# A change to a kernel

A Trainium2 kernel in Tile for eight cores. Each change is traced through the code before it is run; then its result is given, and at the end why.

## The inputs

From the reference program:

~~~python
kernel_name = 'mk_recurrent_d1_jaxref_r4_74a9dc'
~~~

The reference program's inputs, by name, type and shape, before any split over the cores:

~~~text
L0_attn_x: bfloat16 [8, 512, 256]
L0_attn_Wq: bfloat16 [256, 256]
L0_attn_bq: bfloat16 [256]
L0_attn_Wdown: bfloat16 [256, 64]
L0_attn_bdown: bfloat16 [64]
L0_attn_Wup: bfloat16 [64, 512]
L0_attn_bup: bfloat16 [512]
L0_attn_Wout: bfloat16 [256, 256]
L0_attn_bout: bfloat16 [256]
L0_ffn_W_qkv: bfloat16 [256, 768]
L0_ffn_b_qkv: bfloat16 [768]
L0_ffn_W_gate: bfloat16 [256, 8]
L0_ffn_b_gate: bfloat16 [8]
L0_ffn_W_experts: bfloat16 [8, 256, 256]
L0_ffn_b_experts: bfloat16 [8, 256]
~~~

## The kernel

This version passes the check below.

~~~python
import ml_dtypes
import numpy as np
import concourse.bass as bass
import concourse.tile as tile
from concourse import mybir
from concourse.libnrt import (
    PhysicalAddress,
    get_dma_mask_from_physical,
    logical_to_physical_core_id,
)
_N_CORES = 8
F32 = mybir.dt.float32
BF16 = mybir.dt.bfloat16
ACTF = mybir.ActivationFunctionType
ALU = mybir.AluOpType
AX = mybir.AxisListType
ENG = mybir.EngineType
T, D, H, HD, E, DL = 512, 256, 16, 16, 8, 64
NT = T // 128
NG = 4
def input_shard_spec():
    return {"L0_attn_x": (("core_a", "core_b", "hbm"), None, None)}
def _view(t, off, dims):
    b = t[:] if not isinstance(t, bass.AP) else t
    return bass.AP(b.tensor, b.offset + off, [b.ap[0], *[list(d) for d in dims]])
def _route(arm):
    base = arm.logical - arm.logical % 8
    phys = lambda r: logical_to_physical_core_id(base + r, arm.node_id_4, trn_type="TRN2")
    dst = phys(0)
    masks = [get_dma_mask_from_physical(phys(r), dst) for r in range(8)]
    return arm.logical % 8, masks, PhysicalAddress.from_phys(dst, node_id=arm.node_id_4)
def kernel(tc: tile.TileContext, ins: dict, outs: list) -> None:
    nc = tc.nc
    ins = {k: v[tuple(slice(None) for _ in v.shape)] for k, v in ins.items()}
    x_in = ins["L0_attn_x"][0]
    out = outs[0][:, :, :]
    ident_d = nc.inline_tensor(np.eye(128, dtype=np.float32).astype(ml_dtypes.bfloat16), name="ident_c")
    ind_d = nc.inline_tensor(np.repeat(np.eye(8, dtype=np.float32), 16, axis=0).astype(ml_dtypes.bfloat16), name="ind_c")
    with (
        tc.tile_pool(name="const", bufs=1) as cp,
        tc.tile_pool(name="work", bufs=2) as wp,
        tc.tile_pool(name="pp", bufs=4) as pp,
        tc.tile_pool(name="dram", bufs=1, space=bass.MemoryType.DRAM) as dp,
    ):
        recv = cp.tile([128, 8, NT, D], BF16, name="recv")
        with tc.collective(
            replica_groups=[list(range(8))], shared_outs=[recv[:]], sems=NT + 1
        ) as cc:
            with tc.manual_schedule(engines={ENG.PE, ENG.SP}):
                _body(tc, nc, ins, x_in, out, ident_d, ind_d, cp, wp, pp, dp, recv, cc)
def _body(tc, nc, ins, x_in, out, ident_d, ind_d, cp, wp, pp, dp, recv, cc):
    scpool = [tc.tile_pool(name=f"sc{i}", bufs=1, space=bass.MemoryType.PSUM, reuse_waits="tile") for i in range(2)]
    scps = [scpool[0].__enter__()]
    pa = tc.tile_pool(name="pa", bufs=5, space=bass.MemoryType.PSUM)
    mp = pa.__enter__()
    x_sb = cp.tile([128, NT, D], BF16, name="x_sb")
    xv = x_in.rearrange("(t p) d -> p t d", p=128)
    nc.sync.dma_start(out=x_sb[:, 0:2, :], in_=xv[:, 0:2, :])
    nc.scalar.dma_start(out=x_sb[:, 2:4, :], in_=xv[:, 2:4, :])
    ident = cp.tile([128, 128], BF16, name="ident")
    nc.sync.dma_start(out=ident[:], in_=ident_d[:, :])
    wqkv = cp.tile([128, 2, 3 * D], BF16, name="wqkv")
    wqv = ins["L0_ffn_W_qkv"].rearrange("(k p) c -> p k c", p=128)
    nc.sync.dma_start(out=wqkv[:, 0, :], in_=wqv[:, 0, :])
    nc.scalar.dma_start(out=wqkv[:, 1, :], in_=wqv[:, 1, :])
    bqkv = cp.tile([1, 3 * D], BF16, name="bqkv")
    nc.scalar.dma_start(out=bqkv[:], in_=ins["L0_ffn_b_qkv"].unsqueeze(0))
    wg = cp.tile([128, 2, E], BF16, name="wg")
    nc.sync.dma_start(out=wg[:], in_=ins["L0_ffn_W_gate"].rearrange("(k p) c -> p k c", p=128))
    bg = cp.tile([128, E], BF16, name="bg")
    nc.sync.dma_start(out=bg[:], in_=ins["L0_ffn_b_gate"].unsqueeze(0).broadcast_to([128, E]))
    wdn = cp.tile([128, 2, DL], BF16, name="wdn")
    nc.sync.dma_start(out=wdn[:], in_=ins["L0_attn_Wdown"].rearrange("(k p) c -> p k c", p=128))
    bdn = cp.tile([1, DL], BF16, name="bdn")
    nc.sync.dma_start(out=bdn[:], in_=ins["L0_attn_bdown"].unsqueeze(0))
    wup = cp.tile([128, 2 * D], BF16, name="wup")
    nc.gpsimd.memset(wup[:], 0.0)
    nc.sync.dma_start(out=wup[0:DL, :], in_=ins["L0_attn_Wup"][:, :])
    nc.sync.dma_start(out=wup[DL:DL + 1, :], in_=ins["L0_attn_bup"].unsqueeze(0))
    wq = cp.tile([128, 2, D], BF16, name="wq")
    nc.sync.dma_start(out=wq[:], in_=ins["L0_attn_Wq"].rearrange("(k p) c -> p k c", p=128))
    bqb = cp.tile([128, D], BF16, name="bqb")
    nc.sync.dma_start(out=bqb[:], in_=ins["L0_attn_bq"].unsqueeze(0).broadcast_to([128, D]))
    we = cp.tile([128, 2, E, D], BF16, name="we")
    for k in range(2):
        nc.sync.dma_start(
            out=we[:, k, :, :],
            in_=ins["L0_ffn_W_experts"][:, k * 128:(k + 1) * 128, :].rearrange("e p f -> p e f"),
        )
    be = cp.tile([128, D], BF16, name="be")
    nc.gpsimd.memset(be[:], 0.0)
    nc.sync.dma_start(out=be[0:E, :], in_=ins["L0_ffn_b_experts"][:, :])
    nc.sync.dma_start(out=be[32:33, :], in_=ins["L0_ffn_b_qkv"][2 * D:3 * D].unsqueeze(0))
    wo = cp.tile([128, 2, D], BF16, name="wo")
    nc.sync.dma_start(out=wo[:], in_=ins["L0_attn_Wout"].rearrange("(k p) c -> p k c", p=128))
    bo = cp.tile([128, D], BF16, name="bo")
    nc.sync.dma_start(out=bo[:], in_=ins["L0_attn_bout"].unsqueeze(0).broadcast_to([128, D]))
    ones = cp.tile([1, 1], BF16, name="ones")
    nc.vector.memset(ones[:], 1.0)
    eps = cp.tile([128, 1], F32, name="eps")
    nc.vector.memset(eps[:], 1e-5)
    kbd = [cp.tile([128, T // 16, 128], BF16, name=f"kbd{i}") for i in range(2)]
    vbd = [cp.tile([128, T // 16, 128], BF16, name=f"vbd{i}") for i in range(2)]
    warm = cp.tile([128, 512], BF16, name="warm")
    nc.vector.memset(warm[:], 0.0)
    nc.vector.memset(kbd[0][:], 0.0)
    ind = cp.tile([128, 8], BF16, name="ind")
    nc.gpsimd.dma_start(out=ind[:], in_=ind_d[:, :])
    latT = cp.tile([128, T], BF16, name="latT")
    nc.gpsimd.memset(latT[DL:128, :], 0.0)
    nc.gpsimd.memset(latT[DL:DL + 1, :], 1.0)
    vF = cp.tile([128, NT, H, HD + 1], BF16, name="vF")
    nc.gpsimd.memset(vF[:, :, :, HD:HD + 1], 1.0)
    cT = cp.tile([128, T], BF16, name="cT")
    nc.gpsimd.memset(cT[:], 0.0)
    nc.gpsimd.memset(cT[32:33, :], 1.0)
    io = cp.tile([128, E], F32, name="io")
    for e in range(E):
        nc.gpsimd.memset(io[:, e:e + 1], float(e))
    for z in (vbd[0], kbd[1], vbd[1]):
        nc.gpsimd.memset(z[:], 0.0)
    wps = mp.tile([128, 512], F32, name="wps", tag="b")
    for _ in range(10):
        nc.tensor.matmul(wps[:], lhsT=warm[:, 0:128], rhs=warm[:], start=True, stop=True)
    st = cp.tile([128, NT, 6], F32, name="st")
    mv = cp.tile([128, NT, 2], F32, name="mv")
    sd = cp.tile([128, NT], F32, name="sd")
    rstd = cp.tile([128, NT], F32, name="rstd")
    xn = cp.tile([128, NT, D], BF16, name="xn")
    xnT = cp.tile([128, 2, T], BF16, name="xnT")
    nc.scalar.activation(out=sd[:, 0:1], in_=eps[:], func=ACTF.Sqrt)
    for hf in range(2):
        h2 = slice(2 * hf, 2 * hf + 2)
        for t in (2 * hf, 2 * hf + 1):
            nc.vector.bn_stats(out=st[:, t, :], in_=x_sb[:, t, :])
            nc.vector.bn_aggr(out=mv[:, t, :], in_=st[:, t, :])
        nc.scalar.activation(out=sd[:, h2], in_=mv[:, h2, 1], func=ACTF.Sqrt, bias=eps[:, 0:1])
    edum = cp.tile([128, 1], F32, name="edum")
    nc.scalar.activation(out=edum[:], in_=sd[:, 3:4], func=ACTF.Exp, scale=0.0)
    def ln(hf):
        h2 = slice(2 * hf, 2 * hf + 2)
        nc.vector.reciprocal(out=rstd[:, h2], in_=sd[:, h2])
        pt = mp.tile([128, 2, 512], BF16, name="pt", tag="b")
        for t in (2 * hf, 2 * hf + 1):
            nc.vector.tensor_scalar(
                out=xn[:, t, :], in0=x_sb[:, t, :], scalar1=mv[:, t, 0:1], scalar2=rstd[:, t:t + 1],
                op0=ALU.subtract, op1=ALU.mult,
            )
            for k in range(2):
                nc.tensor.transpose(
                    out=pt[:, k, (t % 2) * 128:(t % 2 + 1) * 128], in_=xn[:, t, k * 128:(k + 1) * 128],
                    identity=ident[:]
                )
        nc.vector.tensor_copy(out=xnT[:, :, hf * 256:hf * 256 + 256], in_=pt[:, :, 0:256])
    def head(g, j):
        o, b = divmod(g, 2)
        return 8 * b + 2 * j + o
    bF = cp.tile([128, 4], F32, name="bF")
    bd = cp.tile([DL, 1], F32, name="bd")
    def biases():
        pbq = mp.tile([128, 512], F32, name="pbq", tag="b")
        for b in range(2):
            for i in range(2):
                nc.tensor.matmul(pbq[:, 2 * b + i:2 * b + i + 1],
                                 lhsT=bqkv[0:1, i * D + 128 * b:i * D + 128 * b + 128], rhs=ones[0:1, 0:1],
                                 start=True, stop=True)
        nc.tensor.matmul(pbq[0:DL, 8:9], lhsT=bdn[0:1, :], rhs=ones[0:1, 0:1], start=True, stop=True)
        nc.vector.tensor_copy(out=bF[:], in_=pbq[:, 0:4])
        nc.vector.tensor_copy(out=bd[:], in_=pbq[0:DL, 8:9])
    qkF = [cp.tile([128, 2, T], BF16, name=f"qkF{g}") for g in range(NG)]
    def projF(b, lo, hi):
        cs = slice(lo, hi)
        for i in range(2):
            ps = mp.tile([128, 512], F32, name="ps", tag="b")
            for k in range(2):
                nc.tensor.matmul(ps[:, 0:hi - lo], lhsT=wqkv[:, k, i * D + 128 * b:i * D + 128 * b + 128],
                                 rhs=xnT[:, k, cs], start=(k == 0), stop=(k == 1))
            bias = bF[:, 2 * b + i:2 * b + i + 1]
            if i == 1:
                nc.scalar.activation(out=qkF[b][:, i, cs], in_=ps[:, 0:hi - lo], func=ACTF.Identity, bias=bias)
            else:
                nc.vector.tensor_scalar(out=qkF[b][:, i, cs], in0=ps[:, 0:hi - lo], scalar1=bias, scalar2=None,
                                        op0=ALU.add)
    def shift(b):
        nc.sync.dma_start(out=qkF[2 + b][0:112, :, :], in_=qkF[b][16:128, :, :])
    def projVF(t2):
        ps = mp.tile([128, 512], F32, name="ps", tag="b")
        for t in (2 * t2, 2 * t2 + 1):
            for k in range(2):
                nc.tensor.matmul(
                    ps[:, (t % 2) * D:(t % 2 + 1) * D], lhsT=xnT[:, k, t * 128:(t + 1) * 128],
                    rhs=wqkv[:, k, 2 * D:3 * D], start=(k == 0), stop=(k == 1),
                )
        nc.vector.tensor_copy(
            out=vF[:, 2 * t2:2 * t2 + 2, :, 0:HD], in_=ps[:].rearrange("p (t h d) -> p t h d", t=2, h=H)
        )
    moe_sb = cp.tile([128, NT, D], F32, name="moe_sb")
    s_sb = cp.tile([128, NT, D], F32, name="s_sb")
    acc = {}
    def scores(us, sc):
        for kt in range(NT):
            for i, (c, g, j) in enumerate(us):
                r = slice(32 * j, 32 * j + 16)
                nc.tensor.matmul(
                    sc[:, i, kt * 128:(kt + 1) * 128], lhsT=qkF[g][r, 1, kt * 128:(kt + 1) * 128],
                    rhs=qkF[g][r, 0, c * 128:(c + 1) * 128], start=True, stop=True,
                )
    def pvmul(us, p):
        for i, (c, g, j) in enumerate(us):
            if c not in acc:
                acc[c] = [accp.tile([128, H, HD + 1], F32, name="accF", tag="acc"), 0]
            a = acc[c][0]
            h = head(g, j)
            for kt in range(NT):
                nc.tensor.matmul(a[:, h, :], lhsT=p[:, i, kt * 128:(kt + 1) * 128], rhs=vF[:, kt, h, :],
                                 start=(kt == 0), stop=(kt == NT - 1))
            acc[c][1] += 1
            if c < NT - 1:
                if acc[c][1] == H:
                    fin1(c, 0, H)
            elif acc[c][1] == H // 2:
                fin1(c, 0, H // 2)
                fin2(c, 0, H // 2)
                store(c, 0, H // 2)
            elif acc[c][1] == H:
                fin1(c, H // 2, H)
                fin2(c, H // 2, H)
                store(c, H // 2, H)
    zs = [cp.tile([128, D], F32, name=f"z{c}") for c in range(NT)]
    ys = [cp.tile([128, D], BF16, name=f"y{c}") for c in range(NT)]
    def fin1(c, h0, h1):
        with tc.high_priority():
            a = acc[c][0]
            n = h1 - h0
            rec = wp.tile([128, H], F32, name="recF")
            nc.vector.reciprocal(out=rec[:, 0:n], in_=a[:, h0:h1, HD])
            nc.vector.tensor_tensor(
                out=zs[c][:, h0 * HD:h1 * HD].rearrange("p (h d) -> p h d", h=n), in0=a[:, h0:h1, 0:HD],
                in1=rec[:, 0:n].unsqueeze(2).broadcast_to([128, n, HD]), op=ALU.mult,
            )
    def fin2(c, h0=0, h1=H):
        cs = slice(h0 * HD, h1 * HD)
        n = (h1 - h0) * HD
        z, y = zs[c][:, cs], ys[c][:, cs]
        nc.vector.tensor_tensor(out=z, in0=z, in1=moe_sb[:, c, cs], op=ALU.add)
        th = wp.tile([128, D], F32, name="th")
        nc.scalar.activation(out=th[:, 0:n], in_=z, func=ACTF.Tanh, scale=0.5)
        u = wp.tile([128, D], F32, name="u")
        nc.vector.tensor_tensor(out=u[:, 0:n], in0=z, in1=s_sb[:, c, cs], op=ALU.mult)
        w = wp.tile([128, D], F32, name="w")
        nc.vector.scalar_tensor_tensor(out=w[:, 0:n], in0=th[:, 0:n], scalar=1.0, in1=u[:, 0:n], op0=ALU.add, op1=ALU.mult)
        nc.vector.tensor_tensor(out=y, in0=w[:, 0:n], in1=x_sb[:, c, cs], op=ALU.add)
        send(c, cs)
    def sem_of(c, cs):
        return cc.sems[c + (cs.start > 0)]
    def send(c, cs):
        for arm in tc.SwitchCoreId([ENG.Pool]):
            rank, masks, dst = _route(arm)
            cc.remote_dma(
                recv[:, rank, c, cs], ys[c][:, cs], remote_sem=sem_of(c, cs), pid=dst.pnc, routing_id=dst.rid,
                dma_engine_mask=masks[rank],
            )
    def store(c, h0=0, h1=H):
        cs = slice(h0 * HD, h1 * HD)
        ov = out.rearrange("r (c p) d -> c p r d", p=128)
        for arm in tc.SwitchCoreId([ENG.Pool, ENG.SP]):
            rank, masks, dst = _route(arm)
            if rank == 0:
                cc.wait_inc(sem_of(c, cs), sum(m.bit_count() for m in masks), acquire=[recv[:, :, c, cs]])
                nc.sync.dma_start(out=ov[c][:, :, cs], in_=recv[:, :, c, cs])
    NB = T // 8
    bo2 = cp.tile([128, D], F32, name="bo2")
    qd = cp.tile([128, NT, HD, H], BF16, name="qd")
    kd = cp.tile([128, NT, HD, H], BF16, name="kd")
    vn = cp.tile([128, NT, H, HD], BF16, name="vn")
    qD = dp.tile([T, D], BF16, name="qD")
    kD = dp.tile([T, D], BF16, name="kD")
    vD = dp.tile([T, D], BF16, name="vD")
    oD = dp.tile([T, D], BF16, name="oD")
    dD = dp.tile([T, H], F32, name="dD")
    qx = [cp.tile([128, NB // 2, H], BF16, name=f"qx{i}") for i in range(2)]
    def lat(hf):
        cs = slice(hf * 256, hf * 256 + 256)
        pl = mp.tile([128, 512], F32, name="pl", tag="b")
        for k in range(2):
            nc.tensor.matmul(pl[0:DL, 0:256], lhsT=wdn[:, k, :], rhs=xnT[:, k, cs], start=(k == 0), stop=(k == 1))
        nc.vector.tensor_scalar(out=latT[0:DL, cs], in0=pl[0:DL, 0:256], scalar1=bd[:, 0:1], scalar2=None, op0=ALU.add)
    def L_proj(t):
        ts_ = slice(t * 128, (t + 1) * 128)
        pk = mp.tile([128, 512], F32, name="pk", tag="b")
        nc.tensor.matmul(pk[:], lhsT=latT[:, ts_], rhs=wup[:], start=True, stop=True)
        pkv = pk[:].rearrange("p (g d) -> p g d", g=H)
        nc.scalar.copy(out=kd[:, t, :, :], in_=pkv[:, :, 0:16].rearrange("p g d -> p d g"))
        nc.scalar.copy(out=vn[:, t, :, :], in_=pkv[:, :, 16:32])
        pq = mp.tile([128, 512], F32, name="pq", tag="b")
        for k in range(2):
            nc.tensor.matmul(pq[:, 0:D], lhsT=xnT[:, k, ts_], rhs=wq[:, k, :], start=(k == 0), stop=(k == 1))
        nc.vector.tensor_tensor(
            out=qd[:, t, :, :], in0=pq[:, 0:D].rearrange("p (h d) -> p d h", h=H),
            in1=bqb[:].rearrange("p (h d) -> p d h", h=H), op=ALU.add,
        )
    def L_store(hf):
        rows, tt = slice(hf * 256, hf * 256 + 256), slice(2 * hf, 2 * hf + 2)
        for sb, dr in ((kd, kD), (vn, vD), (qd, qD)):
            nc.sync.dma_start(out=dr[rows, :].rearrange("(t p) c -> p t c", p=128),
                              in_=sb[:, tt, :, :].rearrange("p t a b -> p t (a b)"))
    def L_load(hf):
        rows = slice(hf * 256, hf * 256 + 256)
        for eng, dr, bd_ in ((nc.gpsimd, vD, vbd), (nc.sync, kD, kbd)):
            src = dr[rows, :].rearrange("(n t) (d g) -> t d n g", t=8, d=16)
            for t8 in range(8):
                eng.dma_start(out=bd_[hf][16 * t8:16 * t8 + 16, :, 16 * t8:16 * t8 + 16], in_=src[t8])
        nc.sync.dma_start(out=qx[hf][:], in_=qD[rows, :].rearrange("(n t) (d h) -> (t d) n h", t=8, d=16))
    et, dn = {}, {}
    def L_scores(hf, sc):
        for n in range(NB // 2):
            nc.tensor.matmul(sc[:, 0, n * H:(n + 1) * H], lhsT=kbd[hf][:, n, :], rhs=qx[hf][:, n, :], start=True, stop=True)
    def L_exp(hf, sc):
        et[hf] = wp.tile([128, NB // 2, H], BF16, name="et")
        nc.scalar.activation(out=et[hf][:].rearrange("p n h -> p (n h)"), in_=sc[:, 0, :], func=ACTF.Exp, scale=0.25)
    def L_pv(hf, sc):
        nc.tensor.matmul(sc[0:8, 1, :], lhsT=ind[:], rhs=et[hf][:].rearrange("p n h -> p (n h)"), start=True, stop=True)
        for n in range(NB // 2):
            nc.tensor.matmul(sc[:, 0, n * H:(n + 1) * H], lhsT=vbd[hf][:, n, :], rhs=et[hf][:, n, :], start=True, stop=True)
    def L_ev(hf, sc):
        rows = slice(hf * 256, hf * 256 + 256)
        dS = wp.tile([8, NB // 2, H], F32, name="dS")
        nc.vector.tensor_copy(out=dS[:].rearrange("p n h -> p (n h)"), in_=sc[0:8, 1, :])
        oS = wp.tile([128, NB // 2, H], BF16, name="oS")
        with tc.high_priority():
            nc.vector.tensor_copy(out=oS[:].rearrange("p n h -> p (n h)"), in_=sc[:, 0, :])
        nc.sync.dma_start(out=dD[rows, :].rearrange("(n t) h -> t n h", t=8), in_=dS[:])
        nc.sync.dma_start(out=oD[rows, :].rearrange("(n t) (d h) -> (t d) n h", t=8, d=16), in_=oS[:])
        dt_ = wp.tile([128, 2, H], F32, name="dt")
        nc.sync.dma_start(out=dt_[:], in_=dD[rows, :].rearrange("(t p) h -> p t h", p=128))
        ot = wp.tile([128, 2, HD, H], BF16, name="ot")
        nc.sync.dma_start(out=ot[:].rearrange("p t d h -> p t (d h)"), in_=oD[rows, :].rearrange("(t p) c -> p t c", p=128))
        dn[hf] = [dt_, ot]
    def L_tr(hf):
        dt_, ot = dn[hf]
        rc = wp.tile([128, 2, H], F32, name="rcL")
        nc.vector.reciprocal(out=rc[:], in_=dt_[:])
        o = wp.tile([128, 2, H, HD], BF16, name="oL")
        po = mp.tile([128, 2, 2, 256], BF16, name="po", tag="b")
        for i in range(2):
            nc.vector.tensor_tensor(out=o[:, i, :, :].rearrange("p h d -> p d h"), in0=ot[:, i, :, :],
                                    in1=rc[:, i, :].unsqueeze(1).broadcast_to([128, HD, H]), op=ALU.mult)
            for k in range(2):
                nc.tensor.transpose(out=po[:, i, k, 0:128], in_=_view(o, i * D + k * 128, [[1, 128]]), identity=ident[:])
        oT = wp.tile([128, 2, 2, 128], BF16, name="oT")
        nc.vector.tensor_copy(out=oT[:], in_=po[:, :, :, 0:128])
        dn[hf] = oT
    def L_out(hf):
        oT = dn[hf]
        pso = mp.tile([128, 2, D], F32, name="pso", tag="b")
        for i in range(2):
            for k in range(2):
                nc.tensor.matmul(pso[:, i, :], lhsT=oT[:, i, k, :], rhs=wo[:, k, :], start=(k == 0), stop=(k == 1))
        nc.vector.scalar_tensor_tensor(
            out=s_sb[:, 2 * hf:2 * hf + 2, :], in0=pso[:], scalar=0.5,
            in1=bo2[:].unsqueeze(1).broadcast_to([128, 2, D]), op0=ALU.mult, op1=ALU.add,
        )
    def gating1():
        pg = mp.tile([128, 512], F32, name="pg", tag="b")
        for t in range(NT):
            for k in range(2):
                nc.tensor.matmul(pg[:, t * E:(t + 1) * E], lhsT=xnT[:, k, t * 128:(t + 1) * 128],
                                 rhs=wg[:, k, :], start=(k == 0), stop=(k == 1))
        lg = cp.tile([128, NT, E], F32, name="lg")
        nc.vector.tensor_tensor(
            out=lg[:], in0=pg[:, 0:NT * E].rearrange("p (t e) -> p t e", t=NT),
            in1=bg[:].unsqueeze(1).broadcast_to([128, NT, E]), op=ALU.add,
        )
        m8 = cp.tile([128, NT, E], F32, name="m8")
        i8 = cp.tile([128, NT, E], mybir.dt.uint32, name="i8")
        for t in range(NT):
            nc.vector.max(out=m8[:, t, :], in_=lg[:, t, :])
            nc.vector.max_index(out=i8[:, t, :], in_max=m8[:, t, :], in_values=lg[:, t, :])
        idx = cp.tile([128, NT, 2], F32, name="idx")
        nc.vector.tensor_copy(out=idx[:], in_=i8[:, :, 0:2])
        dl = cp.tile([128, NT, E], F32, name="dl")
        nc.vector.tensor_tensor(out=dl[:], in0=lg[:], in1=m8[:, :, 0:1].broadcast_to([128, NT, E]), op=ALU.subtract)
        eg = cp.tile([128, NT, E], F32, name="eg")
        nc.scalar.activation(out=eg[:], in_=dl[:], func=ACTF.Exp)
        sg = cp.tile([128, NT], F32, name="sg")
        nc.vector.tensor_reduce(out=sg[:], in_=eg[:], axis=AX.X, op=ALU.add)
        rg = cp.tile([128, NT], F32, name="rg")
        nc.vector.reciprocal(out=rg[:], in_=sg[:])
        mk = cp.tile([128, NT, 2, E], F32, name="mk")
        iob = io[:].unsqueeze(1).broadcast_to([128, NT, E])
        for i in range(2):
            nc.vector.tensor_tensor(out=mk[:, :, i, :], in0=iob, in1=idx[:, :, i:i + 1].broadcast_to([128, NT, E]),
                                    op=ALU.is_equal)
        nc.vector.tensor_tensor(out=mk[:, :, 0, :], in0=mk[:, :, 0, :], in1=mk[:, :, 1, :], op=ALU.add)
        nc.vector.tensor_tensor(out=eg[:], in0=eg[:], in1=rg[:].unsqueeze(2).broadcast_to([128, NT, E]), op=ALU.mult)
        cb = cp.tile([128, NT, E], BF16, name="cb")
        nc.vector.tensor_tensor(out=cb[:], in0=eg[:], in1=mk[:, :, 0, :], op=ALU.mult)
        return cb
    def gating2(cb):
        pc = mp.tile([128, 1024], BF16, name="pc", tag="b")
        for t in range(NT):
            nc.tensor.transpose(out=pc[0:E, t * 128:(t + 1) * 128], in_=cb[:, t, :], identity=ident[:])
        nc.vector.tensor_copy(out=cT[0:E, :], in_=pc[0:E, 0:T])
        cd = dp.tile([E, T], BF16, name="cd")
        nc.sync.dma_start(out=cd[:], in_=cT[0:E, :])
        return cT, cd
    def gating3():
        cT, cd = st_moe["c"]
        for hf in range(2):
            cbc = cp.tile([128, E, 256], BF16, name=f"cbc{hf}")
            nc.sync.dma_start(
                out=cbc[:], in_=cd[:, hf * 256:hf * 256 + 256].unsqueeze(0).broadcast_to([128, E, 256])
            )
            st_moe["b", hf] = cbc
            st_moe["xs", hf] = cp.tile([128, E, 2, 256], BF16, name=f"xs{hf}")
    st_moe = {}
    def moe_xs(hf, e0):
        cbc, xs = st_moe["b", hf], st_moe["xs", hf]
        for e in range(e0, e0 + 4):
            nc.vector.tensor_tensor(
                out=xs[:, e, :, :], in0=xnT[:, :, hf * 256:hf * 256 + 256],
                in1=cbc[:, e, :].unsqueeze(1).broadcast_to([128, 2, 256]), op=ALU.mult
            )
    def moe_mm(t, part):
        cT, xs = st_moe["c"][0], st_moe["xs", t // 2]
        ts_ = slice(t * 128, (t + 1) * 128)
        if part == 0:
            st_moe[t] = mp.tile([128, 512], F32, name="pm", tag="b")
            nc.tensor.matmul(st_moe[t][:, 0:D], lhsT=cT[:, ts_], rhs=be[:], start=True, stop=False)
        pm = st_moe[t]
        for e in range(4 * part, 4 * part + 4):
            for k in range(2):
                nc.tensor.matmul(pm[:, 0:D], lhsT=xs[:, e, k, (t % 2) * 128:(t % 2) * 128 + 128], rhs=we[:, k, e, :],
                                 start=False, stop=(e == E - 1 and k == 1))
        if part == 1:
            nc.vector.tensor_copy(out=moe_sb[:, t, :], in_=pm[:, 0:D])
    units = [(c, g, j) for c in range(NT) for g in ((0, 1, 2, 3) if c < NT - 1 else (0, 2, 1, 3)) for j in range(4)]
    groups = [units[0:2]] + [units[i:i + 3] for i in range(2, 62, 3)] + [units[62:64]]
    items = [("F", u) for u in groups]
    for pos, it in ((6, ("A", 0)), (9, ("B", 0)), (11, ("A", 1)), (14, ("B", 1))):
        items.insert(pos, it)
    todo = {}
    def at(i, *fns):
        todo.setdefault(i, []).extend(fns)
    def gate2():
        st_moe["c"] = gating2(cb)
    at(0, lambda: L_store(1))
    at(0, lambda: gating3(), lambda: L_load(1))
    at(0, lambda: nc.gpsimd.tensor_scalar(out=bo2[:], in0=bo[:], scalar1=0.5, scalar2=None, op0=ALU.mult))
    for i in range(4):
        at(1 + i, lambda i=i: moe_xs(i // 2, 4 * (i % 2)))
    at(4, lambda: moe_mm(0, 0))
    at(5, lambda: moe_mm(0, 1))
    at(7, lambda: moe_mm(1, 0))
    at(8, lambda: moe_mm(1, 1))
    at(10, lambda: moe_mm(2, 0))
    at(12, lambda: moe_mm(2, 1))
    at(13, lambda: moe_mm(3, 0))
    at(15, lambda: moe_mm(3, 1))
    at(16, lambda: L_tr(0))
    at(17, lambda: L_out(0), lambda: fin2(0), lambda: fin2(1), lambda: store(0), lambda: store(1))
    at(19, lambda: L_tr(1))
    at(20, lambda: L_out(1))
    at(22, lambda: fin2(2), lambda: store(2))
    n = len(items)
    sct, pt = {}, {}
    def mm(i):
        kind, u = items[i]
        sct[i] = scps[i % 2].tile([128, 3, T], F32, name="scores", tag="sc")
        {"F": scores, "A": L_scores, "B": L_pv}[kind](u, sct[i])
    def act(i):
        kind, u = items[i]
        if kind == "F":
            m = len(u)
            pt[i] = pp.tile([128, 3, T], BF16, name="p")
            nc.scalar.activation(out=pt[i][:, 0:m, :], in_=sct[i][:, 0:m, :], func=ACTF.Exp, scale=0.25)
        else:
            (L_exp if kind == "A" else L_ev)(u, sct[i])
    ln(0)
    ln(1)
    biases()
    projF(0, 0, 256)
    lat(0)
    projF(0, 256, T)
    shift(0)
    cb = gating1()
    lat(1)
    L_proj(0)
    mm(0)
    act(0)
    L_proj(1)
    L_store(0)
    projF(1, 0, T)
    shift(1)
    projVF(0)
    projVF(1)
    L_proj(2)
    L_proj(3)
    gate2()
    L_load(0)
    pa.__exit__(None, None, None)
    scps.append(scpool[1].__enter__())
    with (
        tc.tile_pool(name="acc", bufs=1, space=bass.MemoryType.PSUM, reuse_waits="tile") as accp,
        tc.tile_pool(name="misc", bufs=1, space=bass.MemoryType.PSUM, reuse_waits="tile") as mp,
    ):
        for i in range(n):
            if i:
                act(i)
            if i + 1 < n:
                mm(i + 1)
            for fn in todo.get(i, ()):
                fn()
            if i and items[i - 1][0] == "F":
                pvmul(items[i - 1][1], pt[i - 1])
        pvmul(items[n - 1][1], pt[n - 1])
    for p in reversed(scpool):
        p.__exit__(None, None, None)
~~~

## The check

Each version is built for the chip and then run in the instruction-level simulator with its race detector on. The run must end, and the outputs must be finite and agree with the reference within bounds. A version can fail by a data race, a semaphore race, a deadlock, NaN or inf, wrong values, a read of memory that it has not written, or a refusal by the build. The simulator fills memory that was never written with NaN and refuses most reads of bytes that still belong to an earlier tile. Tile gives a tile its slot at its first write; tiles of one tag take their slots in the order in which the code first writes them, while other ready work may be reordered; a deadlock over slots is found when the kernel is built.

## Change 1, to the kernel above

~~~diff
--- before.py
+++ after.py
@@ -39,7 +39,7 @@
     with (
         tc.tile_pool(name="const", bufs=1) as cp,
         tc.tile_pool(name="work", bufs=2) as wp,
-        tc.tile_pool(name="pp", bufs=4) as pp,
+        tc.tile_pool(name="pp", bufs=5) as pp,
         tc.tile_pool(name="dram", bufs=1, space=bass.MemoryType.DRAM) as dp,
     ):
         recv = cp.tile([128, 8, NT, D], BF16, name="recv")
@@ -208,7 +208,7 @@
     def pvmul(us, p):
         for i, (c, g, j) in enumerate(us):
             if c not in acc:
-                acc[c] = [accp.tile([128, H, HD + 1], F32, name="accF", tag="acc"), 0]
+                acc[c] = [_view(accp.tile([128, 512], F32, name="accF", tag="acc"), 0, [[HD + 1, H], [1, HD + 1]]), 0]
             a = acc[c][0]
             h = head(g, j)
             for kt in range(NT):
@@ -428,37 +428,37 @@
             st_moe[t] = mp.tile([128, 512], F32, name="pm", tag="b")
             nc.tensor.matmul(st_moe[t][:, 0:D], lhsT=cT[:, ts_], rhs=be[:], start=True, stop=False)
         pm = st_moe[t]
-        for e in range(4 * part, 4 * part + 4):
-            for k in range(2):
-                nc.tensor.matmul(pm[:, 0:D], lhsT=xs[:, e, k, (t % 2) * 128:(t % 2) * 128 + 128], rhs=we[:, k, e, :],
-                                 start=False, stop=(e == E - 1 and k == 1))
-        if part == 1:
+        for i in range((0, 5, 11)[part], (5, 11, 16)[part]):
+            e, k = divmod(i, 2)
+            nc.tensor.matmul(pm[:, 0:D], lhsT=xs[:, e, k, (t % 2) * 128:(t % 2) * 128 + 128], rhs=we[:, k, e, :],
+                             start=False, stop=(i == 15))
+        if part == 2:
             nc.vector.tensor_copy(out=moe_sb[:, t, :], in_=pm[:, 0:D])
     units = [(c, g, j) for c in range(NT) for g in ((0, 1, 2, 3) if c < NT - 1 else (0, 2, 1, 3)) for j in range(4)]
     groups = [units[0:2]] + [units[i:i + 3] for i in range(2, 62, 3)] + [units[62:64]]
     items = [("F", u) for u in groups]
-    for pos, it in ((6, ("A", 0)), (9, ("B", 0)), (11, ("A", 1)), (14, ("B", 1))):
+    for pos, it in ((8, ("A", 0)), (10, ("B", 0)), (12, ("A", 1)), (14, ("B", 1))):
         items.insert(pos, it)
     todo = {}
     def at(i, *fns):
         todo.setdefault(i, []).extend(fns)
     def gate2():
         st_moe["c"] = gating2(cb)
-    at(0, lambda: L_store(1))
-    at(0, lambda: gating3(), lambda: L_load(1))
-    at(0, lambda: nc.gpsimd.tensor_scalar(out=bo2[:], in0=bo[:], scalar1=0.5, scalar2=None, op0=ALU.mult))
-    for i in range(4):
-        at(1 + i, lambda i=i: moe_xs(i // 2, 4 * (i % 2)))
-    at(4, lambda: moe_mm(0, 0))
-    at(5, lambda: moe_mm(0, 1))
-    at(7, lambda: moe_mm(1, 0))
-    at(8, lambda: moe_mm(1, 1))
-    at(10, lambda: moe_mm(2, 0))
-    at(12, lambda: moe_mm(2, 1))
-    at(13, lambda: moe_mm(3, 0))
-    at(15, lambda: moe_mm(3, 1))
-    at(16, lambda: L_tr(0))
-    at(17, lambda: L_out(0), lambda: fin2(0), lambda: fin2(1), lambda: store(0), lambda: store(1))
+    def keep_warm(k):
+        f = accp.tile([128, 512], F32, name="accF", tag="acc")
+        for _ in range(k):
+            nc.tensor.matmul(f[:], lhsT=warm[:, 0:128], rhs=warm[:], start=True, stop=True)
+    at(0, gate2, lambda: projVF(0), lambda: projVF(1))
+    at(1, lambda: L_proj(2), lambda: L_proj(3), lambda: L_store(1), gating3, lambda: L_load(0), lambda: L_load(1))
+    at(1, lambda: nc.gpsimd.tensor_scalar(out=bo2[:], in0=bo[:], scalar1=0.5, scalar2=None, op0=ALU.mult))
+    at(3, lambda: moe_xs(0, 0), lambda: moe_xs(0, 4))
+    at(4, lambda: moe_xs(1, 0), lambda: moe_xs(1, 4))
+    for t, its in enumerate(((5, 6, 8), (10, 11, 12), (16, 17, 18), (21, 22, 23))):
+        for part, i in enumerate(its):
+            at(i, lambda t=t, part=part: moe_mm(t, part))
+    at(14, lambda: L_tr(0))
+    at(15, lambda: L_out(0))
+    at(16, lambda: fin2(0), lambda: fin2(1), lambda: store(0), lambda: store(1))
     at(19, lambda: L_tr(1))
     at(20, lambda: L_out(1))
     at(22, lambda: fin2(2), lambda: store(2))
@@ -482,37 +482,40 @@
     projF(0, 0, 256)
     lat(0)
     projF(0, 256, T)
-    shift(0)
     cb = gating1()
     lat(1)
-    L_proj(0)
     mm(0)
     act(0)
+    shift(0)
+    projF(1, 0, T)
+    L_proj(0)
     L_proj(1)
     L_store(0)
-    projF(1, 0, T)
     shift(1)
-    projVF(0)
-    projVF(1)
-    L_proj(2)
-    L_proj(3)
-    gate2()
-    L_load(0)
     pa.__exit__(None, None, None)
     scps.append(scpool[1].__enter__())
-    with (
-        tc.tile_pool(name="acc", bufs=1, space=bass.MemoryType.PSUM, reuse_waits="tile") as accp,
-        tc.tile_pool(name="misc", bufs=1, space=bass.MemoryType.PSUM, reuse_waits="tile") as mp,
-    ):
-        for i in range(n):
-            if i:
-                act(i)
-            if i + 1 < n:
-                mm(i + 1)
-            for fn in todo.get(i, ()):
-                fn()
-            if i and items[i - 1][0] == "F":
-                pvmul(items[i - 1][1], pt[i - 1])
-        pvmul(items[n - 1][1], pt[n - 1])
-    for p in reversed(scpool):
+    early = tc.tile_pool(name="early", bufs=2, space=bass.MemoryType.PSUM, reuse_waits="tile")
+    mp = early.__enter__()
+    late = []
+    pend = []
+    for i in range(n):
+        if i:
+            act(i)
+        if items[i][0] == "F":
+            pend.append(i)
+        if i == 3:
+            early.__exit__(None, None, None)
+            for nm in ("acc", "misc"):
+                late.append(tc.tile_pool(name=nm, bufs=1, space=bass.MemoryType.PSUM, reuse_waits="tile"))
+            accp, mp = [p.__enter__() for p in late]
+        if i + 1 < n:
+            mm(i + 1)
+        for fn in todo.get(i, ()):
+            fn()
+        if i == 3:
+            keep_warm(3)
+        while i >= 3 and pend and (pend[0] < i or i == n - 1):
+            k = pend.pop(0)
+            pvmul(items[k][1], pt[k])
+    for p in reversed(scpool[:1] + [scpool[1]] + late):
         p.__exit__(None, None, None)
~~~

### Trace

1. The diff, hunk by hunk.
 - `pp` goes from 4 to 5 bufs (SBUF tag `p`, 3072 B per slot).
 - `accF` becomes a `[128, 512]` F32 tile read through `_view` as `[128, 16, 17]` (PSUM tag `acc`).
 - `moe_mm` has three parts instead of two (tag `b`).
 - A/B items are inserted at 8, 10, 12, 14, and the `todo` table is rewritten. `keep_warm` is added on tag `acc`.
 - `shift`, `projF(1)` and `L_proj` are reordered. `gate2`, `projVF`, `L_proj(2)`/`(3)` and `L_load(0)` move into the loop.
 - An `early` PSUM pool of 2 bufs comes between `pa` and `acc`/`misc`. `pvmul` is held in `pend` until i = 3.

2. Space. `pp` gains 3072 B. The large SBUF tiles are recv 16384, kbd and vbd 32768, xs 16384, we 8192, cbc 8192, qkF 8192, roughly 20 KiB in `wp` and 15 KiB in `pp`. With the rest this comes to around 170 KiB, against about 208 KiB usable by the Trainium skill's SBUF page. PSUM: `sc0` 3 + `pa` 5 = 8 banks; then 3 + 3 + `early` 2 = 8; then 3 + 3 + 1 + 1 = 8. A `[128, 512]` F32 tile is exactly one bank, and `pc` `[128, 1024]` BF16 is also 2048 B.

3. Pool nesting. `pa` exits, `sc1` enters, `early` enters, `early` exits at i = 3, then `acc` and `misc` enter. The closing loop reverses `[sc0, sc1, acc, misc]`, which is last in, first out. Could a function see the wrong `mp`? `mp` and `accp` are locals of `_body` captured by closures, so each call gets the current pool. `keep_warm` and `pvmul` run only at i >= 3, after `accp` is bound.

4. The view. `[[HD + 1, H], [1, HD + 1]]` spans 16·17 = 272 of 512 columns, with partition dim `b.ap[0]`. `a[:, h, :]` is columns 17h to 17h+16; for h = 15 that is 255 to 271. The slices in `fin1`, `a[:, h0:h1, HD]` and `a[:, h0:h1, 0:HD]`, keep their shapes. The AP still carries the tile's tensor, the route already taken by `_view(o, ...)` in `L_tr`, so accesses remain attributable to the tile. Matmul output and DVE input are legal on PSUM.

5. Accumulation bits in the acc bank. Every head runs kt = 0..3 consecutively with `start=(kt == 0)`, and PE is under `manual_schedule`. The skill's PSUM page says a first matmul clears bits, not data, over the bank, so earlier heads' finished sums survive. `keep_warm(3)` writes its own `accF` first; nobody reads it. Does it leave garbage under `acc[0]`? The first matmul of each head overwrites, and `fin1` reads only the written 272 columns. Its tile has no later accessor, so the single slot can pass on to `acc[0]`.

6. Item positions. 22 groups plus 4 give n = 26. Groups 0–7 are items 0–7, A0 = 8, group 8 = 9, B0 = 10, group 9 = 11, A1 = 12, group 10 = 13, B1 = 14, and group g ≥ 11 = g + 4, ending at group 21 = item 25. The last `todo` key is 23, so nothing is dropped.

7. The `pend` loop. At i = 3 `pend` is [0, 1, 2, 3]; items 0, 1, 2 run and 3 stays. At i = 4 item 3 runs. At i = 9, `pend` is [9] because item 8 is an A, so nothing runs; item 9 runs at i = 10. At i = 25, items 24 and 25 both run. Are probability slots short? `act(0)`..`act(3)` take four slots before any `pvmul`, `act(4)` takes the fifth, and `act(5)` reuses the slot freed by `pvmul(0)`, issued at i = 3 ahead of `mm(5)` at i = 4. No cycle forms.

8. Score inputs. `mm(1)` uses g = 0 and 1; `projF(1, 0, T)` precedes it. `mm(3)` (units 8, 9, 10) uses g = 2, whose rows come from `shift(0)`, issued before the loop. g = 3 units (12 to 15) come after `shift(1)`. Units read rows up to 32·3+15 = 111, within the 112 copied rows. `vF` is written by `projVF` at i = 0 and first read at i = 3.

9. Latent path. `L_proj(2)`, `L_proj(3)`, `L_store(1)`, `gating3`, `L_load(0)`, `L_load(1)` run in that order at i = 1, with `L_store(0)` before the loop. `gate2` at i = 0 sets `st_moe["c"]` before `gating3` reads it. `mm(8)` at i = 7 needs `kbd[0]` and `qx[0]`; `mm(10)` at i = 9 needs `et[0]` from `act(8)`; `mm(12)` and `mm(14)` follow the same pattern with `et[1]`. Seven `early` tiles rotate over two banks, each evacuated by ACT or DVE.

10. MoE. Parts cover i = 0–4, 5–10, 11–15: all 16 (e, k) pairs once, `stop` at 15, copy at part 2. `xs` for hf 0 is filled at i = 3 and for hf 1 at i = 4, before 5 and 16. Does anything take the one `misc` bank during an open sum? Sums hold it over 5–8, 10–12, 16–18 and 21–23; `L_tr`/`L_out` use 14, 15, 19, 20. The intervals are disjoint, so there is no slot deadlock.

11. Finalisation. Unit 15 is in item 5, so `fin1(0)` is at i = 6; unit 31 in item 13, `fin1(1)` at 14; both precede `fin2` at 16. `moe_sb[0]` and `moe_sb[1]` are ready at 8 and 12, and `s_sb[0:2]` at 15 with `bo2` from 1. Unit 47 is in item 20, `fin1(2)` at 21, `fin2(2)` at 22, after `moe_sb[2]` at 18 and `L_out(1)` at 20. The tight case is c = 3: unit 55 is in item 22, so its half `fin2(3)` is in `pvmul` at i = 23. `moe_mm(3, 2)` is also at i = 23, but the `todo` loop runs before the `while`, so `moe_sb[3]` is written first.

12. SP order and collective waits. `store(0)` at 16 may block SP until every core sends. `L_ev(1)`'s DMAs are emitted by `act(14)`, ahead of it, and no later PE step needs SP. Both sends precede both stores within i = 16. `sem_of` and the counts are untouched.

13. Weighing. No missing writer, shared open accumulation or slot cycle was found. The riskiest new access is `moe_sb[3]` read in the same iteration that writes it, closed by `for fn in todo.get(i, ())` standing before the `while`. Next is the strided `accF` view, closed by its 272-column span and per-head groups. The forecast is that the version passes.

Verdict before the run: it passes the check (chance of passing: 86 in 100).

### Result

The version passed the check.

## Why change 1 passed

A near version read memory that it had not written, or went out of bounds:

~~~text
concourse.bass_interp.WorkerFailure: Worker process crashed during simulation: 1 (exit code 1), 2 (exit code 1), 3 (exit code 1), 4 (exit code 1), 5 (exit code 1), 6 (exit code 1), 7 (exit code 1), 8 (exit code 1)
Worker 1 raised RuntimeError: Attempt to read data for sbuf tensor moe_sb_223 (id: 47) accessed memory that's uninitialized
(The other workers' errors are in this exception's `raised`, and on stderr.)
~~~

From that version to this one:

~~~diff
--- before.py
+++ after.py
@@ -454,12 +454,12 @@
     at(3, lambda: moe_xs(0, 0), lambda: moe_xs(0, 4))
     at(4, lambda: moe_xs(1, 0), lambda: moe_xs(1, 4))
-    for t, its in enumerate(((5, 6, 8), (10, 12, 14), (17, 18, 19), (22, 23, 24))):
+    for t, its in enumerate(((5, 6, 8), (10, 11, 12), (16, 17, 18), (21, 22, 23))):
         for part, i in enumerate(its):
             at(i, lambda t=t, part=part: moe_mm(t, part))
-    at(15, lambda: L_tr(0))
-    at(16, lambda: L_out(0))
-    at(17, lambda: fin2(0), lambda: fin2(1), lambda: store(0), lambda: store(1))
-    at(20, lambda: L_tr(1))
-    at(21, lambda: L_out(1))
+    at(14, lambda: L_tr(0))
+    at(15, lambda: L_out(0))
+    at(16, lambda: fin2(0), lambda: fin2(1), lambda: store(0), lambda: store(1))
+    at(19, lambda: L_tr(1))
+    at(20, lambda: L_out(1))
     at(22, lambda: fin2(2), lambda: store(2))
     n = len(items)
~~~

The narrowest place is `moe_sb[:, 3, :]`. With A and B items at 8, 10, 12 and 14, n is 26. Group 18 (units 53 to 55) is item 22, so its `pvmul` runs at i = 23. Unit 55 is the eighth head of c = 3, so `elif acc[c][1] == H // 2` calls `fin2(c, 0, H // 2)`, which reads `in1=moe_sb[:, c, cs]`.

Here `moe_mm(3, 2)`, which holds the only copy into that slice, sits at i = 23 through `(21, 22, 23)`. `for fn in todo.get(i, ())` stands before the `while` that calls `pvmul`, so the write is emitted first.

The near version had `(22, 23, 24)`: its copy came one iteration after the read. The message names `moe_sb_223` as uninitialized. It names no instruction, but this is the only read of `moe_sb` that precedes its write: there `fin2(0)` and `fin2(1)` at 17 follow copies at 8 and 14, `fin2(2)` at 22 follows 19, and the second half of c = 3 at 25 follows 24.

The deciding rule comes from code and message: a slice must be written, in the order the code emits, before it is read. Moving `L_tr` and `L_out` one earlier keeps the single `misc` bank free for sums at 16 to 18 and 21 to 23.

On a chip. No chip run of this version is shown, and a pass in the simulator leaves that open.

The trace in hindsight. The forecast was right. Step 11 decided it: it placed unit 55 in item 22, `fin2(3)` at i = 23, and found the copy of `moe_mm(3, 2)` in the same iteration ahead of the `while`. Recounted, item positions, unit-to-item map, `pend` order, seven `early` tiles and `misc` intervals all agree. The result settles, for the build and the simulator, the doubts about the `accF` view, the pool nesting and the `pp` slots.

To carry over. When a producer is split into more parts spread over a software-pipelined schedule, compute the iteration of its last part and of the earliest consumer, including consumers called implicitly by a counter such as half the heads, and check which comes first inside a shared iteration.
